# A change to a kernel

A Trainium2 kernel in Tile for eight cores. Each change is traced through the code before it is run; then its result is given, and at the end why.

## The inputs

From the reference program:

~~~python
kernel_name = 'mk_prb_d1_jaxref_r8_fab4a4'
_drawn_inputs = setup_float32
def setup_float32(seed: int=0):
    np.random.seed(seed)
    _w = jnp.asarray
    def _L0_attn_setup():
        import jax, jax.numpy as jnp
        import numpy as np
        EPS = 1e-08
        GROUPS = 128
        def log_g(x):
            return jnp.where(x >= 0, jnp.log(jax.nn.relu(x) + 0.5 + EPS), -jax.nn.softplus(-x) + EPS)
        def grouped_linear(x, W):
            B, S, D = x.shape
            G = W.shape[0]
            xg = x.reshape(B, S, G, D // G)
            y = jnp.einsum('bsgi,goi->bsgo', xg, W)
            return y.reshape(B, S, -1)
        def parallel_scan_log(log_coeffs, log_values):
            a_star = jnp.cumsum(log_coeffs + EPS, axis=1)
            log_h0_plus_b_star = jax.lax.cumlogsumexp(log_values - a_star, axis=1)
            return jnp.exp(a_star + log_h0_plus_b_star)
        key = jax.random.key(0)
        k_x, k_f, k_i, k_h = jax.random.split(key, 4)
        B, S, D, H = (4, 1024, 128, 128)
        din_g, dout_g = (D // GROUPS, H // GROUPS)
        fan_in = din_g
        bound = 1.0 / np.sqrt(fan_in)
        x_t = jax.random.normal(k_x, (B, S, D), dtype=jnp.float32)
        Wf = jax.random.uniform(k_f, (GROUPS, dout_g, din_g), jnp.float32, -bound, bound)
        Wi = jax.random.uniform(k_i, (GROUPS, dout_g, din_g), jnp.float32, -bound, bound)
        Wh = jax.random.uniform(k_h, (GROUPS, dout_g, din_g), jnp.float32, -bound, bound)
        return {'x_t': x_t, 'Wf': Wf, 'Wi': Wi, 'Wh': Wh}
    _L0_attn_in = _L0_attn_setup()
    def _L0_ffn_setup():
        import jax, jax.numpy as jnp
        import numpy as np
        TOP_K = 2
        key = jax.random.key(0)
        ks = jax.random.split(key, 5)
        B, T, D, F, E = (4, 256, 128, 512, 8)
        s = 0.02
        return {'x': jax.random.normal(ks[0], (B, T, D), jnp.float32), 'gate_w': jax.random.normal(ks[1], (D, E), jnp.float32) * s, 'w1': jax.random.normal(ks[2], (E, D, F), jnp.float32) * s, 'w3': jax.random.normal(ks[3], (E, D, F), jnp.float32) * s, 'w2': jax.random.normal(ks[4], (E, F, D), jnp.float32) * s}
    _L0_ffn_in = _L0_ffn_setup()
    _d = {'L0_attn_x_t': _L0_attn_in['x_t'], 'L0_attn_Wf': _L0_attn_in['Wf'], 'L0_attn_Wi': _L0_attn_in['Wi'], 'L0_attn_Wh': _L0_attn_in['Wh'], 'L0_ffn_gate_w': _L0_ffn_in['gate_w'], 'L0_ffn_w1': _L0_ffn_in['w1'], 'L0_ffn_w3': _L0_ffn_in['w3'], 'L0_ffn_w2': _L0_ffn_in['w2']}
    _x0 = _d['L0_attn_x_t']
    _d['L0_attn_x_t'] = jax.random.normal(jax.random.fold_in(jax.random.key(0), 1), (8, 256, 128), dtype=_x0.dtype)
    del _x0
    return _d
def setup_float32(seed=0):
    import zlib
    import numpy as np
    out = dict(_drawn_inputs(seed))
    spreads = {}
    factors = {'L0_ffn_gate_w': 8.0,
     'L0_ffn_w1': 8.0,
     'L0_ffn_w3': 8.0,
     'L0_ffn_w2': 8.0,
     'L0_attn_Wf': 6.197,
     'L0_attn_Wi': 5.353}
    for name, (base, spread) in spreads.items():
        noise = np.random.default_rng([zlib.crc32(name.encode()), seed]).standard_normal(out[name].shape)
        drawn = base * np.exp(spread * noise) if base else spread * noise
        out[name] = jnp.asarray(drawn.astype(out[name].dtype))
    for name, factor in factors.items():
        out[name] = (out[name] * factor).astype(out[name].dtype)
    return out
def setup_inputs():
    return {k: jnp.asarray(v).astype(jnp.bfloat16) for k, v in setup_float32(0).items()}
~~~

## The kernel

This version passes the check below.

~~~python
import concourse.bass as bass
import concourse.tile as tile
from concourse import mybir
from concourse import replica_groups as rg
from concourse.libnrt import PhysicalAddress
FP32 = mybir.dt.float32
BF16 = mybir.dt.bfloat16
ALU = mybir.AluOpType
ACTF = mybir.ActivationFunctionType
AX = mybir.AxisListType
ET = mybir.EngineType
B, S, D, E, F = 8, 256, 128, 8, 512
LN_EPS = 1e-5
EPS = 1e-8
C = 96
def input_shard_spec():
    return {"L0_attn_x_t": (("core_a", "core_b", "hbm"), None, None)}
def kernel(tc, ins, outs):
    nc = tc.nc
    with (
        tc.tile_pool(name="const", bufs=1) as cp,
        tc.tile_pool(name="work", bufs=1) as wp,
        tc.tile_pool(name="rot", bufs=4) as rp,
        tc.tile_pool(name="ps_m", bufs=1, space=bass.MemoryType.PSUM) as ps_m,
        tc.tile_pool(name="ps_1", bufs=2, space=bass.MemoryType.PSUM) as ps_1,
        tc.tile_pool(name="ps_3", bufs=2, space=bass.MemoryType.PSUM) as ps_3,
        tc.tile_pool(name="ps_y", bufs=2, space=bass.MemoryType.PSUM) as ps_y,
        tc.tile_pool(name="ps_o", bufs=1, space=bass.MemoryType.PSUM) as ps_o,
    ):
        body(tc, nc, ins, outs[0], cp, wp, rp, ps_m, ps_1, ps_3, ps_y, ps_o)
def body(tc, nc, ins, out, cp, wp, rp, ps_m, ps_1, ps_3, ps_y, ps_o):
    x = ins["L0_attn_x_t"]
    V, A, G, T = nc.vector, nc.scalar, nc.gpsimd, nc.tensor
    ordered = tc.manual_schedule(engines={ET.PE, ET.Activation, ET.DVE, ET.Pool, ET.SP})
    ordered.__enter__()
    x_sb = cp.tile([128, 2, D], BF16, name="x_sb")
    nc.sync.dma_start(out=x_sb[:], in_=x[0].rearrange("(p j) d -> p j d", j=2))
    g_sb = cp.tile([128, E], BF16, name="g_sb")
    A.dma_start(out=g_sb[:], in_=ins["L0_ffn_gate_w"][:, :])
    A.preload_act_table_set("natural_log_exp_and_others")
    wb = cp.tile([128, 2], BF16, name="wb")
    wa = cp.tile([128, 4], FP32, name="wa")
    wn = cp.tile([128, 1], FP32, name="wn")
    A.dma_start(out=wb[:, 0:1], in_=ins["L0_attn_Wf"].rearrange("g o i -> g (o i)"))
    nc.sync.dma_start(out=wb[:, 1:2], in_=ins["L0_attn_Wi"].rearrange("g o i -> g (o i)"))
    G.dma_start(out=wa[:, 2:3], in_=ins["L0_attn_Wh"].rearrange("g o i -> g (o i)"))
    w1 = cp.tile([128, E, F], BF16, name="w1")
    w3 = cp.tile([128, E, F], BF16, name="w3")
    w2 = cp.tile([128, E, 4, D], BF16, name="w2")
    for e0 in range(0, E, 2):
        sl = slice(e0, e0 + 2)
        nc.sync.dma_start(out=w1[:, sl, :], in_=ins["L0_ffn_w1"][sl].rearrange("e d f -> d e f"))
        nc.sync.dma_start(out=w3[:, sl, :], in_=ins["L0_ffn_w3"][sl].rearrange("e d f -> d e f"))
        nc.sync.dma_start(
            out=w2[:, sl, :, :], in_=ins["L0_ffn_w2"][sl].rearrange("e (p c) d -> p e c d", c=4)
        )
    warm = cp.tile([128, 512], BF16, name="warm")
    V.memset(warm[:], 0.0)
    ones = cp.tile([128, 128], BF16, name="ones")
    V.memset(ones[:], 1.0)
    eps_c = cp.tile([128, 1], FP32, name="eps_c")
    V.memset(eps_c[:], LN_EPS)
    rep = cp.tile([128, 2, 8], FP32, name="rep")
    V.memset(rep[:], 3.0e38)
    every = cp.tile([128, 8, S], BF16, name="every")
    V.memset(every[:], 0.0)
    ident = cp.tile([128, 128], BF16, name="ident")
    G.memset(ident[:], 0.0)
    G.affine_select(
        out=ident[:], in_=ident[:], compare_op=ALU.not_equal, fill=1.0,
        base=0, pattern=[[-1, 128]], channel_multiplier=1,
    )
    upper = cp.tile([128, 128], BF16, name="upper")
    G.affine_select(
        out=upper[:], in_=ones[:], compare_op=ALU.is_ge, fill=0.0,
        base=0, pattern=[[1, 128]], channel_multiplier=-1,
    )
    slot_i = cp.tile([128, C], mybir.dt.int32, name="slot_i")
    G.iota(slot_i[:], pattern=[[1, C]], base=1, channel_multiplier=0)
    slot = cp.tile([128, C], BF16, name="slot")
    G.tensor_copy(out=slot[:], in_=slot_i[:])
    cc_cm = tc.collective(
        replica_groups=[list(range(8))], shared_outs=[every[:]], sems=1
    )
    cc = cc_cm.__enter__()
    def warmup(k, w=512):
        wps = ps_1.tile([128, 512], FP32, name="wps", tag="h1")
        for _ in range(k):
            T.matmul(wps[:, :w], lhsT=warm[:, :128], rhs=warm[:, :w], start=True, stop=True)
    warmup(4)
    st = wp.tile([128, 2, 6], FP32, name="st")
    mv = wp.tile([128, 2, 2], FP32, name="mv")
    for j in range(2):
        V.bn_stats(out=st[:, j, :], in_=x_sb[:, j, :])
    for j in range(2):
        V.bn_aggr(out=mv[:, j, :], in_=st[:, j, :])
    xT_ps = ps_m.tile([128, 2, 128], BF16, name="xT_ps", tag="m")
    for j in range(2):
        T.transpose(xT_ps[:, j, :], x_sb[:, j, :], ident[:])
    lg_ps = ps_y.tile([128, 3, E], FP32, name="lg_ps", tag="y")
    T.matmul(lg_ps[:, 2, :], lhsT=ones[:], rhs=g_sb[:], start=True, stop=True)
    o_ps = ps_o.tile([128, 2, D], FP32, name="o_ps")
    T.matmul(o_ps[:], lhsT=ident[:], rhs=x_sb[:], start=True, stop=False, skip_group_check=True)
    warmup(1)
    warmup(1, 192)
    xT = wp.tile([128, 2, 128], BF16, name="xT")
    A.copy(out=xT[:], in_=xT_ps[:])
    gc = wp.tile([128, E], FP32, name="gc")
    V.scalar_tensor_tensor(
        out=gc[:], in0=lg_ps[:, 2, :], scalar=-1.0 / D, in1=g_sb[:], op0=ALU.mult, op1=ALU.add
    )
    rstd = wp.tile([128, 2], FP32, name="rstd")
    lnv = wp.tile([128, 2], FP32, name="lnv")
    A.activation(out=lnv[:], in_=mv[:, :, 1], func=ACTF.Ln, bias=eps_c[:])
    A.activation(out=rstd[:], in_=lnv[:], func=ACTF.Exp, scale=-0.5)
    G.tensor_copy(out=wa[:, 0:2], in_=wb[:])
    G.tensor_scalar(out=wn[:], in0=wa[:, 2:3], scalar1=-1.0, scalar2=None, op0=ALU.mult)
    G.tensor_scalar(out=wa[:, 3:4], in0=wa[:, 2:3], scalar1=0.5, scalar2=None, op0=ALU.mult)
    gh = wp.tile([128, E], BF16, name="gh")
    V.tensor_copy(out=gh[:], in_=gc[:])
    gl = wp.tile([128, E], BF16, name="gl")
    V.tensor_tensor(out=gl[:], in0=gc[:], in1=gh[:], op=ALU.subtract)
    for j in range(2):
        T.matmul(lg_ps[:, j, :], lhsT=xT[:, j, :], rhs=gh[:], start=True, stop=False)
        T.matmul(lg_ps[:, j, :], lhsT=xT[:, j, :], rhs=gl[:], start=False, stop=True)
    warmup(1, 320)
    xn = wp.tile([128, 2, D], BF16, name="xn")
    xnT_ps = ps_y.tile([128, 2, 128], BF16, name="xnT_ps", tag="y")
    for j in range(2):
        V.tensor_scalar(
            out=xn[:, j, :], in0=x_sb[:, j, :], scalar1=mv[:, j, 0:1],
            scalar2=rstd[:, j : j + 1], op0=ALU.subtract, op1=ALU.mult,
        )
        T.transpose(xnT_ps[:, j, :], xn[:, j, :], ident[:])
    warmup(4)
    z = lg_ps[:, 0:2, :]
    t8 = wp.tile([128, 2, 8], FP32, name="t8")
    for j in range(2):
        V.max(out=t8[:, j, :], in_=z[:, j, :])
    V.tensor_copy(out=rep[:, :, 0:2], in_=t8[:, :, 0:2])
    ar = wp.tile([128, 2, E], FP32, name="ar")
    V.tensor_tensor(
        out=ar[:], in0=z, in1=t8[:, :, 0:1].to_broadcast([128, 2, E]), op=ALU.subtract
    )
    xnT = wp.tile([128, 2, 128], BF16, name="xnT")
    V.tensor_copy(out=xnT[:], in_=xnT_ps[:])
    xa = xnT[:].rearrange("d j p -> d (j p)")
    V.tensor_tensor(
        out=ar[:], in0=ar[:], in1=rstd[:].unsqueeze(2).to_broadcast([128, 2, E]), op=ALU.mult
    )
    ex = wp.tile([128, 2, E], FP32, name="ex")
    A.activation(out=ex[:], in_=ar[:], func=ACTF.Exp)
    ab = wp.tile([128, 2, S], FP32, name="ab")
    pp = wp.tile([128, 2, S], BF16, name="pp")
    for k in range(2):
        V.tensor_scalar(
            out=pp[:, k, :], in0=xa, scalar1=wa[:, k : k + 1], scalar2=-40.0,
            op0=ALU.mult, op1=ALU.max,
        )
        A.activation(out=ab[:, k, :], in_=pp[:, k, :], func=ACTF.Exp, scale=-1.0)
    uu = wp.tile([128, 2, S], FP32, name="uu")
    for k in range(2):
        G.tensor_scalar(
            out=uu[:, k, :], in0=xa, scalar1=wa[:, k : k + 1], scalar2=-40.0,
            op0=ALU.mult, op1=ALU.min,
        )
    G.tensor_tensor(out=uu[:, 0, :], in0=uu[:, 0, :], in1=uu[:, 1, :], op=ALU.subtract)
    zr = wp.tile([128, 2, E], FP32, name="zr")
    for j in range(2):
        V.match_replace(
            out=zr[:, j, :], in_to_replace=rep[:, j, :], in_values=z[:, j, :], imm_value=3.0e38
        )
    A.activation(out=ab[:], in_=ab[:], func=ACTF.Ln, bias=1.0)
    A.preload_act_table_set("silu_and_others")
    pairs = lambda ap: ap.rearrange("p j (g k) -> p g j k", k=2)
    mk = wp.tile([128, 4, 2, 2], BF16, name="mk")
    V.tensor_tensor(out=mk[:], in0=pairs(zr[:]), in1=pairs(z), op=ALU.is_gt)
    pos_ps = ps_m.tile([128, 24], FP32, name="pos_ps", tag="m")
    pv = pos_ps[:, 0:16].rearrange("p (g j k) -> p g j k", g=4, j=2)
    nv = pos_ps[:, 16:24].rearrange("p (g k) -> p g k", g=4)
    T.matmul(pv[:, :, 0, :], lhsT=upper[:], rhs=mk[:, :, 0, :], start=True, stop=True)
    T.matmul(pv[:, :, 1, :], lhsT=upper[:], rhs=mk[:, :, 1, :], start=True, stop=False)
    T.matmul(pv[:, :, 1, :], lhsT=ones[:], rhs=mk[:, :, 0, :], start=False, stop=True)
    for j in range(2):
        T.matmul(nv, lhsT=ones[:], rhs=mk[:, :, j, :], start=j == 0, stop=j == 1)
    warmup(2)
    exm = wp.tile([128, 4, 2, 2], FP32, name="exm")
    den = wp.tile([128, 2], FP32, name="den")
    rden = wp.tile([128, 2], FP32, name="rden")
    V.tensor_tensor(out=exm[:], in0=pairs(ex[:]), in1=mk[:], op=ALU.mult)
    posm = wp.tile([128, 16, 2], BF16, name="posm")
    V.tensor_tensor(
        out=posm[:], in0=pos_ps[:, 0:16].unsqueeze(2).to_broadcast([128, 16, 2]),
        in1=mk[:].rearrange("p g j k -> p (g j k)").unsqueeze(2).to_broadcast([128, 16, 2]),
        op=ALU.mult,
    )
    P = wp.tile([128, 4, 2, 2, C], BF16, name="P")
    Pw = wp.tile([128, 4, 2, 2, C], BF16, name="Pw")
    wi = wp.tile([128, 16, 2], BF16, name="wi")
    slots = slot[:].rearrange("p (s d) -> p s d", d=2).unsqueeze(1).to_broadcast([128, 4, C // 2, 2])
    def per_slot(t, g):
        return t[:, g].rearrange("p j k (s d) -> p (j k) s d", d=2)
    def per_token(t, g):
        return t[:, 4 * g : 4 * g + 4, :].unsqueeze(2).to_broadcast([128, 4, C // 2, 2])
    def choose(g):
        V.tensor_tensor(out=per_slot(P, g), in0=slots, in1=per_token(posm, g), op=ALU.is_equal)
    def weigh(g, eng):
        eng.tensor_tensor(
            out=per_slot(Pw, g), in0=per_slot(P, g), in1=per_token(wi, g), op=ALU.mult
        )
    xg = wp.tile([128, E, C], BF16, name="xg")
    PT = wp.tile([128, E, 2, 128], BF16, name="PT")
    xg_pss, PT_pss = {}, {}
    def gather(g, pool, tag):
        xg_ps = xg_pss[g] = pool.tile([128, 2, C], FP32, name="xg_ps", tag=tag)
        for j in range(2):
            T.matmul(xg_ps[:], lhsT=xn[:, j, :], rhs=P[:, g, j], start=j == 0, stop=j == 1)
    def gather_out(g, eng, k0=0, k1=2):
        (eng.copy if eng is A else eng.tensor_copy)(
            out=xg[:, 2 * g + k0 : 2 * g + k1, :], in_=xg_pss[g][:, k0:k1, :]
        )
    def flip(g):
        PT_ps = PT_pss[g] = ps_m.tile([128, 2, 2, 128], BF16, name="PT_ps", tag="m")
        for k in range(2):
            for j in range(2):
                T.transpose(PT_ps[:C, k, j, :], Pw[:, g, j, k, :], ident[:])
    def flip_out(g, eng):
        (eng.copy if eng is A else eng.tensor_copy)(
            out=PT[:C, 2 * g : 2 * g + 2], in_=PT_pss[g][:C]
        )
    h1s, h3s, s1s, hhs = {}, {}, {}, {}
    ys = {}
    def mm1(e):
        h1 = h1s[e] = ps_1.tile([128, 4, C], FP32, name="h1", tag="h1")
        for c in range(4):
            T.matmul(h1[:, c, :], lhsT=w1[:, e, c::4], rhs=xg[:, e, :], start=True, stop=True)
    def mm3(e):
        h3 = h3s[e] = ps_3.tile([128, 4, C], FP32, name="h3", tag="h3")
        for c in range(4):
            T.matmul(h3[:, c, :], lhsT=w3[:, e, c::4], rhs=xg[:, e, :], start=True, stop=True)
    def silu(e):
        s1 = s1s[e] = rp.tile([128, 4, C], BF16, name="s1", tag="s1")
        A.activation(out=s1[:], in_=h1s[e][:], func=ACTF.Silu)
    def mult(e):
        hh = hhs[e] = rp.tile([128, 4, C], BF16, name="hh", tag="hh")
        V.tensor_tensor(out=hh[:], in0=s1s[e][:], in1=h3s[e][:], op=ALU.mult)
    def mm2(e):
        y_ps = ys[e] = ps_y.tile([128, D], FP32, name="y_ps", tag="y")
        for c in range(4):
            T.matmul(
                y_ps[:C], lhsT=hhs[e][:, c, :], rhs=w2[:, e, c, :],
                start=c == 0, stop=c == 3, skip_group_check=True,
            )
    y_sb = wp.tile([128, E, D], BF16, name="y_sb")
    def y_out(e):
        A.copy(out=y_sb[:C, e, :], in_=ys[e][:C])
    def scatter(e):
        for j in range(2):
            T.matmul(
                o_ps[:, j, :], lhsT=PT[:C, e, j, :], rhs=y_sb[:C, e, :], start=False,
                stop=False, skip_group_check=True,
            )
    cnt_i = wp.tile([128, 1], mybir.dt.int32, name="cnt_i")
    V.reduce_max(out=cnt_i[:], in_=nv, axis=AX.XY)
    choose(0)
    gather(0, ps_y, "y")
    V.reduce_sum(out=den[:], in_=exm[:].rearrange("p g j k -> p j g k"), axis=AX.XY)
    choose(1)
    gather(1, ps_y, "y")
    V.reciprocal(out=rden[:], in_=den[:])
    def weights(j):
        V.tensor_scalar(
            out=wi[:].rearrange("p (g j k) d -> p g j k d", g=4, j=2)[:, :, j],
            in0=exm[:, :, j, :].unsqueeze(3).to_broadcast([128, 4, 2, 2]),
            scalar1=rden[:, j : j + 1], scalar2=None, op0=ALU.mult,
        )
    gather_out(0, V, 0, 1)
    gather_out(0, V, 1, 2)
    choose(2)
    gather_out(1, V)
    weights(0)
    weights(1)
    th = wp.tile([128, 2, S], FP32, name="th")
    tt = wp.tile([128, 2, S], FP32, name="tt")
    hm = wp.tile([128, S], FP32, name="hm")
    t1 = wp.tile([128, S], FP32, name="t1")
    fs = wp.tile([128, 128, 2], FP32, name="fs")
    vs = wp.tile([128, 128, 2], FP32, name="vs")
    hs = wp.tile([128, S], BF16, name="hs")
    e1 = 1.0 + EPS
    jp = lambda ap: ap.rearrange("d (j p) -> d p j", j=2)
    def attention(step):
        if step == 8:
            G.tensor_tensor(out=tt[:, 0, :], in0=ab[:, 0, :], in1=ab[:, 1, :], op=ALU.subtract)
        if step == 1:
            G.tensor_tensor(out=tt[:, 0, :], in0=tt[:, 0, :], in1=uu[:, 0, :], op=ALU.subtract)
        if step == 0:
            A.activation(out=tt[:, 1, :], in_=xa, func=ACTF.Relu, scale=wn[:])
        if step == 2:
            A.activation(out=hm[:], in_=xa, func=ACTF.Relu, scale=wa[:, 3:4])
        if step == 3:
            A.activation(out=th[:, 0, :], in_=tt[:, 0, :], func=ACTF.Tanh, scale=0.5)
            G.tensor_scalar(out=t1[:], in0=th[:, 0, :], scalar1=1.0, scalar2=None, op0=ALU.add)
            G.tensor_scalar(
                out=fs[:], in0=jp(th[:, 0, :]), scalar1=-0.5 * e1, scalar2=0.5 * e1,
                op0=ALU.mult, op1=ALU.add,
            )
        if step == 9:
            A.activation(out=th[:, 1, :], in_=tt[:, 1, :], func=ACTF.Tanh, scale=-0.5)
        if step == 4:
            V.scalar_tensor_tensor(
                out=hm[:], in0=th[:, 1, :], scalar=0.25, in1=hm[:], op0=ALU.mult, op1=ALU.add
            )
        if step == 5:
            V.scalar_tensor_tensor(
                out=vs[:], in0=jp(hm[:]), scalar=0.25 * (1.0 + 2 * EPS), in1=jp(t1[:]),
                op0=ALU.add, op1=ALU.mult,
            )
        if step == 6:
            V.tensor_tensor_scan(
                out=hs[:], data0=fs[:].rearrange("d p j -> d (p j)"),
                data1=vs[:].rearrange("d p j -> d (p j)"), initial=0.0,
                op0=ALU.mult, op1=ALU.add,
            )
        if step == 7:
            for j in range(2):
                T.matmul(
                    o_ps[:, j, :], lhsT=hs[:, j::2], rhs=ident[:], start=False, stop=False,
                    skip_group_check=True,
                )
    def overflow():
        with tc.If(n_max > C):
            posq = wp.tile([128, 2, E], FP32, name="posq")
            wiq = wp.tile([128, 2, E], FP32, name="wiq")
            p1 = wp.tile([128, 2, 2, C], BF16, name="p1")
            un = lambda t: t[:, :, 0].rearrange("p (g j k) -> p g j k", g=4, j=2)
            G.tensor_copy(out=pairs(posq[:]), in_=un(posm))
            G.tensor_copy(out=pairs(wiq[:]), in_=un(wi))
            with tc.For_i(1, -(-S // C)) as _:
                G.tensor_scalar(out=posq[:], in0=posq[:], scalar1=-float(C), scalar2=None, op0=ALU.add)
                with tc.For_i(0, E) as e:
                    ee = bass.ds(e, 1)
                    for j in range(2):
                        G.tensor_scalar(
                            out=p1[:, 0, j, :], in0=slot[:], scalar1=posq[:, j, ee], scalar2=None,
                            op0=ALU.is_equal,
                        )
                        G.tensor_scalar(
                            out=p1[:, 1, j, :], in0=p1[:, 0, j, :], scalar1=wiq[:, j, ee],
                            scalar2=None, op0=ALU.mult,
                        )
                    q_ps = ps_y.tile([128, C], FP32, name="q_ps", tag="y")
                    for j in range(2):
                        T.matmul(
                            q_ps[:], lhsT=xn[:, j, :], rhs=p1[:, 0, j, :], start=j == 0, stop=j == 1
                        )
                    xq = rp.tile([128, C], BF16, name="xq", tag="xq")
                    A.copy(out=xq[:], in_=q_ps[:])
                    q1 = ps_y.tile([128, 4, C], FP32, name="q1", tag="y")
                    q3 = ps_y.tile([128, 4, C], FP32, name="q3", tag="y")
                    for w, q in ((w1, q1), (w3, q3)):
                        for c in range(4):
                            T.matmul(
                                q[:, c, :], lhsT=w[:, ee, c::4].rearrange("d o f -> d (o f)"),
                                rhs=xq[:], start=True, stop=True,
                            )
                    sq = rp.tile([128, 4, C], FP32, name="sq", tag="sq")
                    A.activation(out=sq[:], in_=q1[:], func=ACTF.Silu)
                    vq = rp.tile([128, 4, C], FP32, name="vq", tag="vq")
                    A.copy(out=vq[:], in_=q3[:])
                    hq = rp.tile([128, 4, C], BF16, name="hq", tag="hq")
                    G.tensor_tensor(out=hq[:], in0=sq[:], in1=vq[:], op=ALU.mult)
                    qy = ps_y.tile([128, D], FP32, name="qy", tag="y")
                    for c in range(4):
                        T.matmul(
                            qy[:C], lhsT=hq[:, c, :],
                            rhs=w2[:, ee, c, :].rearrange("p o d -> p (o d)"),
                            start=c == 0, stop=c == 3, skip_group_check=True,
                        )
                    yq = rp.tile([128, D], BF16, name="yq", tag="y")
                    A.copy(out=yq[:C], in_=qy[:C])
                    t_ps = ps_y.tile([128, 2, 128], BF16, name="t_ps", tag="y")
                    for j in range(2):
                        T.transpose(t_ps[:C, j, :], p1[:, 1, j, :], ident[:])
                    tq = rp.tile([128, 2, 128], BF16, name="tq", tag="tq")
                    A.copy(out=tq[:C], in_=t_ps[:C])
                    for j in range(2):
                        T.matmul(
                            o_ps[:, j, :], lhsT=tq[:C, j, :], rhs=yq[:C], start=False,
                            stop=False, skip_group_check=True,
                        )
    n_max = nc.values_load(cnt_i[0:1, 0:1])
    attention(8)
    mm1(0)
    mm3(0)
    mm1(1)
    mm3(1)
    gather(2, ps_m, "m")
    overflow()
    silu(0)
    silu(1)
    weigh(0, G)
    attention(1)
    gather_out(2, A)
    mm1(2)
    silu(2)
    mult(0)
    mm1(3)
    silu(3)
    mm3(2)
    mm2(0)
    y_out(0)
    attention(0)
    attention(2)
    mult(1)
    weigh(1, G)
    flip(0)
    mult(2)
    choose(3)
    weigh(2, G)
    weigh(3, G)
    mm3(3)
    mm2(1)
    flip_out(0, V)
    mult(3)
    mm1(4)
    silu(4)
    y_out(1)
    mm3(4)
    mm2(2)
    gather(3, ps_m, "m")
    gather_out(3, A)
    mult(4)
    mm1(5)
    silu(5)
    y_out(2)
    attention(3)
    mm3(5)
    flip(1)
    flip_out(1, V)
    mm2(3)
    mult(5)
    mm1(6)
    silu(6)
    attention(9)
    y_out(3)
    flip(2)
    flip_out(2, V)
    scatter(0)
    mm3(6)
    mult(6)
    attention(4)
    mm2(4)
    mm1(7)
    silu(7)
    y_out(4)
    scatter(1)
    flip(3)
    flip_out(3, A)
    mm3(7)
    mm2(5)
    y_out(5)
    mult(7)
    attention(5)
    attention(6)
    scatter(2)
    scatter(3)
    mm2(6)
    y_out(6)
    mm2(7)
    y_out(7)
    scatter(4)
    scatter(5)
    scatter(6)
    attention(7)
    scatter(7)
    ordered.__exit__(None, None, None)
    fin = wp.tile([128, 2, D], BF16, name="fin")
    A.copy(out=fin[:], in_=o_ps[:])
    nc.sync.dma_start(out=out[0].rearrange("(p j) d -> p j d", j=2), in_=fin[:])
    fin2 = fin[:].rearrange("p j d -> p (j d)")
    for arm in tc.SwitchCoreId([ET.Pool], n=128):
        r = arm.logical % 8
        base = arm.logical - r
        here = arm.pa.phys
        dst = rg.logical_to_physical_core_id(base, arm.node_id_4)
        if r != 0:
            pa = PhysicalAddress.from_phys(dst)
            cc.remote_dma(
                every[:, r, :], fin2, remote_sem=cc.sems[0], pid=pa.pnc,
                routing_id=pa.rid, dma_engine_mask=rg.get_dma_mask_from_physical(here, dst),
            )
        else:
            cc.wait_entry_barrier(synchronizes=[])
            total = sum(
                bin(rg.get_dma_mask_from_physical(
                    rg.logical_to_physical_core_id(base + q, arm.node_id_4), here)).count("1")
                for q in range(1, 8)
            )
            cc.wait_inc(cc.sems[0], total, acquire=[every[:]])
    cc_cm.__exit__(None, None, None)
    nc.sync.dma_start(
        out=out[1:8].rearrange("r (p j) d -> p r (j d)", j=2), in_=every[:, 1:8, :]
    )
~~~

## The check

Each version is built for the chip and then run in the instruction-level simulator with its race detector on. The run must end, and the outputs must be finite and agree with the reference within bounds. A version can fail by a data race, a semaphore race, a deadlock, NaN or inf, wrong values, a read of memory that it has not written, or a refusal by the build. The simulator fills memory that was never written with NaN and refuses most reads of bytes that still belong to an earlier tile. Tile gives a tile its slot at its first write; tiles of one tag take their slots in the order in which the code first writes them, while other ready work may be reordered; a deadlock over slots is found when the kernel is built.

## Change 1, to the kernel above

~~~diff
--- before.py
+++ after.py
@@ -231,7 +231,8 @@
     h1s, h3s, s1s, hhs = {}, {}, {}, {}
     ys = {}
     def mm1(e):
-        h1 = h1s[e] = ps_1.tile([128, 4, C], FP32, name="h1", tag="h1")
+        pool, tag = (ps_m, "m") if e == 2 else (ps_1, "h1")
+        h1 = h1s[e] = pool.tile([128, 4, C], FP32, name="h1", tag=tag)
         for c in range(4):
             T.matmul(h1[:, c, :], lhsT=w1[:, e, c::4], rhs=xg[:, e, :], start=True, stop=True)
     def mm3(e):
@@ -395,81 +396,81 @@
     mm3(0)
     mm1(1)
     mm3(1)
-    gather(2, ps_m, "m")
     overflow()
+    mm1(2)
+    gather(2, ps_y, "y")
     silu(0)
     silu(1)
     weigh(0, G)
     attention(1)
+    silu(2)
     gather_out(2, A)
-    mm1(2)
-    silu(2)
     mult(0)
     mm1(3)
     silu(3)
     mm3(2)
     mm2(0)
     y_out(0)
-    attention(0)
-    attention(2)
     mult(1)
     weigh(1, G)
-    flip(0)
+    mm3(3)
+    attention(0)
     mult(2)
     choose(3)
     weigh(2, G)
     weigh(3, G)
-    mm3(3)
-    mm2(1)
-    flip_out(0, V)
-    mult(3)
     mm1(4)
     silu(4)
+    flip(0)
+    mm2(1)
     y_out(1)
+    mult(3)
+    flip_out(0, V)
     mm3(4)
-    mm2(2)
+    attention(2)
+    mm1(5)
     gather(3, ps_m, "m")
     gather_out(3, A)
+    silu(5)
     mult(4)
-    mm1(5)
-    silu(5)
+    mm2(2)
     y_out(2)
     attention(3)
     mm3(5)
-    flip(1)
-    flip_out(1, V)
-    mm2(3)
     mult(5)
     mm1(6)
     silu(6)
+    flip(1)
+    flip_out(1, V)
+    scatter(0)
+    mm2(3)
+    y_out(3)
     attention(9)
-    y_out(3)
+    mm3(6)
+    mult(6)
+    mm1(7)
+    silu(7)
+    attention(4)
     flip(2)
     flip_out(2, V)
-    scatter(0)
-    mm3(6)
-    mult(6)
-    attention(4)
+    scatter(1)
     mm2(4)
-    mm1(7)
-    silu(7)
     y_out(4)
-    scatter(1)
+    mm3(7)
+    mult(7)
+    scatter(2)
     flip(3)
     flip_out(3, A)
-    mm3(7)
     mm2(5)
     y_out(5)
-    mult(7)
     attention(5)
     attention(6)
-    scatter(2)
     scatter(3)
     mm2(6)
     y_out(6)
+    scatter(4)
     mm2(7)
     y_out(7)
-    scatter(4)
     scatter(5)
     scatter(6)
     attention(7)
~~~

### Trace

1. Hunks in order.
 - `mm1`: expert 2's `h1` now comes from `ps_m`, tag "m"; the other experts stay in `ps_1`, tag "h1".
 - `gather(2, ps_m, "m")` before `overflow()` becomes `mm1(2)` then `gather(2, ps_y, "y")` after it.
 - `silu(2)` moves ahead of `gather_out(2, A)`.
 - `mm3(3)`, `mm1(4..7)`, the flips, `mm2`, `y_out`, the scatters and `attention(0)`, `(2)`, `(4)`, `(9)` are reordered. No call is lost; each index 0..7 (groups 0..3) still appears once.

2. Space and shape. The pools take 1+2+2+2+1 = 8 banks. `h1` is 4*96*4 = 1536 bytes and `xg_ps` is 2*96*4 = 768, both within a 2048-byte bank. No new slot appears. Every `mm1` matmul is `start=True, stop=True` on its own columns, so the zero region that `first_mm` clears, the bank's bits and not its data, loses no sum. ScalarE reads this PSUM tile in `silu(2)`, which is legal.

3. Does `mm1(2)` read `xg[:, 2, :]` before it is written? `gather_out(1, V)` writes `xg[:, 2:4, :]` in the prologue, ahead of `mm1(0)`. `gather_out(2, A)` writes slices 4:6, disjoint. Later, `mm1(4)` and `mm1(5)` follow `gather_out(2, A)`; `mm1(6)` and `mm1(7)` follow `gather_out(3, A)`. Each read has its writer earlier in the code.

4. Tag "m", one slot. The first writes run xT_ps, pos_ps, h1(2), PT_ps(0), xg_ps(3), PT_ps(1), PT_ps(2), PT_ps(3).
 - pos_ps is last read by `posm` and `cnt_i`, VectorE work before `mm1(2)`.
 - h1(2) is read only by `silu(2)`, coded before `flip(0)`.
 - PT_ps(0) is freed by `flip_out(0, V)` before `gather(3)`; that is freed by `gather_out(3, A)` before `flip(1)`; each later flip follows the previous flip_out.
 No tile is asked for ahead of its predecessor's reader.

5. Tag "y", two slots. xg_ps(0) and xg_ps(1) are copied out before the `tc.If`, leaving its tiles two slots. After it: xg2, y0, y1 (xg2 freed by `gather_out(2, A)`), y2 after `y_out(0)`, y3 after `y_out(1)`, y4 after `y_out(2)`, and finally y7 after `y_out(5)`. All those copies precede the taker.

6. Tag "h1", two slots, now skipping expert 2: 0, 1, 3, 4, 5, 6, 7. h1(3) waits for `silu(0)`, h1(4) for `silu(1)`, h1(5) for `silu(3)`, h1(6) for `silu(4)`, h1(7) for `silu(5)`; all are coded earlier. For "h3", `mm3(2)` follows `mult(0)`, `mm3(3)` follows `mult(1)`, `mm3(4)` follows `mult(2)`, and `mm3(7)` follows `mult(5)`.

7. Tags "s1" and "hh", four slots. s1(4) needs `mult(0)` and s1(7) needs `mult(3)`. hh(4) needs `mm2(0)`, hh(6) needs `mm2(2)`, hh(7) needs `mm2(3)`; all stand ahead.

8. Could the fixed engine orders form a cycle? The densest stretch is `gather(3)` on TensorE: it waits for `flip_out(0, V)`, behind `mult(3)`, which needs `silu(3)` and `mm3(3)`. Both producers are coded earlier. ScalarE reaches `gather_out(3, A)` after `y_out(1)`, needing `mm2(1)`, already ahead of `gather(3)`. On GpSimd `weigh(3, G)` needs `choose(3)`, behind `mult(2)`, which needs `mm3(2)`. Every dependence points backward in one code order, so there is no cycle.

9. Attention. `attention(8)` and `(1)` write `tt[:, 0, :]` before step 3; step 0 writes `tt[:, 1, :]` before step 9; step 2 fills `hm` before step 4. Steps 3 and 4 precede 5, then 6, then 7. The arithmetic keeps its order.

10. Scatter. `scatter(0)` follows `flip_out(0, V)` and `y_out(0)`; `scatter(2)` follows `flip_out(1, V)` and `y_out(2)`; `scatter(4)` follows `flip_out(2, V)` and `y_out(4)`; `scatter(6)` and `(7)` follow `flip_out(3, A)` and `y_out(7)`. All add with `start=False` into `o_ps`, alone in its bank, so only the order of the fp32 sum shifts slightly.

11. The remote exchange and final copies are untouched. The riskiest new access is h1(2) in the single "m" bank between pos_ps and PT_ps(0); `silu(2)` placed before `flip(0)` closes it. The forecast is a pass, the residue being an unseen builder rule.

Verdict before the run: it passes the check (chance of passing: 94 in 100).

### Result

The version passed the check.

## Why change 1 passed

A near version deadlocked:

~~~text
concourse.bass_interp.DeadlockException: Deadlock detected!
Tile q_ps_369 (needed by I-334, BassTileConditionalBlock from kernel.py::333) is waiting for a slot of tag 'y' of pool 'ps_y' (bufs=2); only 1 of that tag's slots is held (by xg_ps_326), but this control-flow block can't start until as many are free as its body uses.
If the tiles on a line above must be live at the same time, raise bufs= for their tag or give some of them another tag.
Core 0, ins I-405, InstActivation from kernel.py::244 deadlocked waiting for instruction I-334, BassTileConditionalBlock from kernel.py::333 to start in instruction I-405
[cut]
~~~

From that version to this one:

~~~diff
--- before.py
+++ after.py
@@ -397,7 +397,7 @@
     mm1(1)
     mm3(1)
+    overflow()
+    mm1(2)
     gather(2, ps_y, "y")
-    mm1(2)
-    overflow()
     silu(0)
     silu(1)
~~~

The easiest place to break was the "y" tag around the conditional block. `overflow()` allocates `q_ps`, `q1`, `q3`, `qy` and `t_ps` on `ps_y`, tag "y", with `bufs=2`. By the message the block cannot start until as many slots are free as its body uses.

In this version `overflow()` stands before `gather(2, ps_y, "y")`. The tiles of that tag written earlier are lg_ps, xnT_ps, xg_ps(0) and xg_ps(1). Their readers, ending with `gather_out(0, V, 1, 2)` and `gather_out(1, V)`, all stand ahead of the block, so both slots come free.

In the near version the lines ran `gather(2, ps_y, "y")`, `mm1(2)`, `overflow()`. Then xg_ps of group 2 held one slot; the message names `xg_ps_326` as the holder and `q_ps_369` as the waiter. Its only reader, `gather_out(2, A)`, stands after `overflow()`, and so does `silu(0)`. The blocked ScalarE instruction I-405 is an InstActivation from kernel.py::244 that waits for the block to start. Counted from the first hunk of change 1, line 244 is the `A.activation` in `silu`, and every call of `silu` stands after `overflow()`.

h1 of expert 2 sits in tag "m", which the body never uses, so moving `mm1(2)` alone is not what frees the block.

On a chip. No chip run of this version is shown, and a pass in the simulator leaves that open.

The trace in hindsight. The forecast was right. Step 5 decided it: xg_ps(0) and xg_ps(1) are copied out before the `tc.If`, "leaving its tiles two slots", and xg2 comes after it. The step did not say that the block needs its slots free before it starts; the near version's message states that.

Step 11 is weak in emphasis: it calls "h1(2) in the single "m" bank" the riskiest access, while the near run shows the sharper edge was the place of `gather(2, ps_y, "y")` relative to `overflow()`.

Step 6's slot chain recounts correctly, as do the 1536 and 768 bytes of step 2. Step 10 is wrong in one detail: it says that "the order of the fp32 sum shifts slightly", but the `start=False` matmuls into `o_ps` (those of `overflow()`, then `scatter(0)` to `scatter(6)`, `attention(7)`, `scatter(7)`) stand in the same order before and after the change. The slip does not touch the verdict.

The pass settles the doubt over an unseen builder rule for this version.

To carry over. With fixed engine orders, when a tile's allocation moves to a tag that a conditional block's body also uses, check that every earlier tile of that tag has its last reader coded before the block, or that as many slots as the body uses are free beside it, since the block starts only once the slots its body uses are free.
